# Two-step software pipeline for the attention loop, with pool sizes rebalanced

A Trainium2 kernel in Tile, reviewed for correctness before it was run.

## The reference

~~~python
import numpy as np
import jax
import jax.numpy as jnp
def _softmax(x, axis=-1):
    return jax.nn.softmax(x, axis=axis)
def _gelu(x):
    return jax.nn.gelu(x, approximate=True)
def _silu(x):
    return jax.nn.silu(x)
def _sigmoid(x):
    return jax.nn.sigmoid(x)
def _layernorm(x, axis=-1, eps=1e-5):
    m = jnp.mean(x, axis=axis, keepdims=True)
    v = jnp.var(x, axis=axis, keepdims=True)
    return (x - m) / jnp.sqrt(v + eps)
def _scatter_add(tgt, idx, src, axis=0):
    return tgt.at[idx].add(src)
def _segment_sum(src, seg, n):
    return jax.ops.segment_sum(src, seg, n)
kernel_name = 'mk_adj_resnorm_d2_adj_256_a046ff'
def setup_inputs(seed: int = 0):
    np.random.seed(seed)
    _w = jnp.asarray
    def _rec_inputs():
        import jax
        import jax.numpy as jnp
        _gk = jax.random.key(seed)
        x = -0.0003929 + 0.9999 * jax.random.normal(jax.random.fold_in(_gk, 1), (16, 1024, 256), jnp.float32)
        _w = (1.0 + jnp.arange(1024, dtype=jnp.float32)) ** -0.5
        _w = _w / _w.mean()
        _pij = jnp.clip(0.03125 * _w[:, None] * _w[None, :], 0.0, 1.0)
        _a = jax.random.uniform(jax.random.fold_in(_gk, 2), (1024, 1024)) < _pij
        _a = jnp.logical_or(_a, jnp.swapaxes(_a, -1, -2))
        _a = jnp.logical_or(_a, jnp.eye(1024, dtype=bool))
        _af = _a.astype(jnp.float32)
        _af = _af * jax.random.uniform(jax.random.fold_in(_gk, 3), (1024, 1024), jnp.float32, 0.05, 1)
        adj = _af
        return x, adj
    x, adj = _rec_inputs()
    def _L0_gnn_setup():
        import jax, jax.numpy as jnp
        import numpy as np
        EPS = 1e-05
        def _batchnorm(x, gamma, beta):
            mu = jnp.mean(x, axis=0)
            var = jnp.var(x, axis=0)
            return (x - mu) * jax.lax.rsqrt(var + EPS) * gamma + beta
        key = jax.random.key(seed)
        ks = jax.random.split(key, 4)
        b, n, d, h, o = (32, 2048, 256, 512, 256)
        features = jax.random.normal(ks[0], (b, n, d), dtype=jnp.float32)
        A = jax.random.uniform(ks[1], (n, n), dtype=jnp.float32)
        lim1 = float(np.sqrt(6.0 / (d + h)))
        W1 = jax.random.uniform(ks[2], (h, d), minval=-lim1, maxval=lim1, dtype=jnp.float32)
        b1 = jnp.zeros((h,), jnp.float32)
        lim2 = float(np.sqrt(6.0 / (h + o)))
        W2 = jax.random.uniform(ks[3], (o, h), minval=-lim2, maxval=lim2, dtype=jnp.float32)
        b2 = jnp.zeros((o,), jnp.float32)
        g1 = jnp.ones((h,), jnp.float32)
        be1 = jnp.zeros((h,), jnp.float32)
        g2 = jnp.ones((o,), jnp.float32)
        be2 = jnp.zeros((o,), jnp.float32)
        return {'features': features, 'A': A, 'W1': W1, 'b1': b1, 'g1': g1, 'be1': be1, 'W2': W2, 'b2': b2, 'g2': g2, 'be2': be2}
    _L0_gnn_all = _L0_gnn_setup()
    _L0_gnn_in = {k: v for k, v in _L0_gnn_all.items() if k in ('W1', 'b1', 'g1', 'be1', 'W2', 'b2', 'g2', 'be2', )}
    del _L0_gnn_all
    def _L1_gnn_setup():
        import jax, jax.numpy as jnp
        import numpy as np
        HEADS = 4
        key = jax.random.key(seed)
        k1, k2, k3 = jax.random.split(key, 3)
        B, N, C = (16, 1024, 256)
        x = jax.random.normal(k1, (B, N, C), dtype=jnp.float32)
        para = jnp.ones((1, C, 32, 32), dtype=jnp.float32)
        adj = jax.random.normal(k2, (N, N), dtype=jnp.float32)
        kv_w = jax.random.normal(k3, (C, 2 * C), dtype=jnp.float32) * 0.02
        return {'x': x, 'para': para, 'adj': adj, 'kv_w': kv_w}
    _L1_gnn_all = _L1_gnn_setup()
    _L1_gnn_in = {k: v for k, v in _L1_gnn_all.items() if k in ('para', 'kv_w', )}
    del _L1_gnn_all
    return {
        "x": x,
        "adj": adj,
        "L0_gnn_W1": _L0_gnn_in["W1"],
        "L0_gnn_b1": _L0_gnn_in["b1"],
        "L0_gnn_g1": _L0_gnn_in["g1"],
        "L0_gnn_be1": _L0_gnn_in["be1"],
        "L0_gnn_W2": _L0_gnn_in["W2"],
        "L0_gnn_b2": _L0_gnn_in["b2"],
        "L0_gnn_g2": _L0_gnn_in["g2"],
        "L0_gnn_be2": _L0_gnn_in["be2"],
        "L1_gnn_para": _L1_gnn_in["para"],
        "L1_gnn_kv_w": _L1_gnn_in["kv_w"],
    }
def reference(x, adj, L0_gnn_W1, L0_gnn_b1, L0_gnn_g1, L0_gnn_be1, L0_gnn_W2, L0_gnn_b2, L0_gnn_g2, L0_gnn_be2, L1_gnn_para, L1_gnn_kv_w):
    import jax
    import jax.numpy as jnp
    def _L0_gnn_ref(features, A, W1, b1, g1, be1, W2, b2, g2, be2):
        import jax, jax.numpy as jnp
        import numpy as np
        EPS = 1e-05
        def _batchnorm(x, gamma, beta):
            mu = jnp.mean(x, axis=0)
            var = jnp.var(x, axis=0)
            return (x - mu) * jax.lax.rsqrt(var + EPS) * gamma + beta
        b, n, d = features.shape
        A_norm = A + jnp.eye(n, dtype=A.dtype)
        deg = jnp.sum(A_norm, axis=0) + jnp.sum(A_norm, axis=1) - jnp.diagonal(A_norm)
        dinv = jax.lax.rsqrt(deg)
        A_hat = A_norm * dinv[:, None] * dinv[None, :]
        agg = jnp.einsum('nm,bmd->bnd', A_hat, features)
        x = agg.reshape(-1, d)
        h = jax.nn.relu(_batchnorm(x @ W1.T + b1, g1, be1))
        out = h @ W2.T + b2
        out = _batchnorm(out, g2, be2)
        return out.reshape(b, n, -1)
    def _L1_gnn_ref(x, para, adj, kv_w):
        import jax, jax.numpy as jnp
        import numpy as np
        HEADS = 4
        B, N, C = x.shape
        h = HEADS
        hd = C // h
        fea = jnp.transpose(x, (0, 2, 1))
        c_adj = jnp.mean(fea, axis=1)
        diff = c_adj[:, None, :] - c_adj[:, :, None]
        A = jnp.abs(jnp.abs(jax.nn.sigmoid(diff) - 0.5) - 0.5) * 2.0
        A_s = (A + jnp.transpose(A, (0, 2, 1))) * 0.5
        Wg = adj[None, :, :] * A_s
        g = jnp.einsum('bcn,bnm->bcm', fea, Wg)
        g = jax.nn.relu(g * para.reshape(1, C, N))
        q = jnp.transpose(g, (0, 2, 1)).reshape(B, N, h, hd).transpose(0, 2, 1, 3)
        kv = (x @ kv_w).reshape(B, N, 2, h, hd).transpose(2, 0, 3, 1, 4)
        k, v = (kv[0], kv[1])
        scale = (1.0 + 1e-06) / (np.sqrt(hd) + 1e-06)
        attn = jax.nn.softmax(jnp.einsum('bhnd,bhmd->bhnm', q, k) * scale, axis=-1)
        out = jnp.einsum('bhnm,bhmd->bhnd', attn, v)
        return out.transpose(0, 2, 1, 3).reshape(B, N, C)
    x = _layernorm(x + _L0_gnn_ref(x, adj, L0_gnn_W1, L0_gnn_b1, L0_gnn_g1, L0_gnn_be1, L0_gnn_W2, L0_gnn_b2, L0_gnn_g2, L0_gnn_be2), axis=-1)
    x = _layernorm(x + _L1_gnn_ref(x, L1_gnn_para, adj, L1_gnn_kv_w), axis=-1)
    return x
~~~

## The kernel before

This version passed the check below.

~~~python
from contextlib import ExitStack
import concourse.bass as bass
import concourse.tile as tile
from concourse import mybir
from concourse.bass import ts
from concourse.masks import make_identity
from concourse._compat import with_exitstack
F32 = mybir.dt.float32
AF = mybir.ActivationFunctionType
OP = mybir.AluOpType
AX = mybir.AxisListType
PSUM = bass.MemoryType.PSUM
DRAM = bass.MemoryType.DRAM
P = 128
EPS = 1e-5
HEADS = 4
@with_exitstack
def gnn_norm_attention_kernel(
    ctx: ExitStack,
    tc: tile.TileContext,
    x: bass.AP,
    adj: bass.AP,
    W1: bass.AP,
    b1: bass.AP,
    g1: bass.AP,
    be1: bass.AP,
    W2: bass.AP,
    b2: bass.AP,
    g2: bass.AP,
    be2: bass.AP,
    para: bass.AP,
    kv_w: bass.AP,
    out: bass.AP,
):
    nc = tc.nc
    B, N, C = x.shape
    H = W1.shape[0]
    NT = N // P
    CT = C // P
    HT = H // P
    FB = 512
    NH = N // FB
    HD = C // HEADS
    scale = (1.0 + 1e-6) / (HD**0.5 + 1e-6)
    const = ctx.enter_context(tc.tile_pool(name="const", bufs=1))
    dram = ctx.enter_context(tc.tile_pool(name="dram", bufs=1, space=DRAM))
    ctx.enter_context(tc.manual_schedule())
    ident = const.tile([P, P], F32, name="ident")
    make_identity(nc, ident)
    ones = const.tile([P, 1], F32, name="ones")
    nc.vector.memset(ones, 1.0)
    mhalf = const.tile([P, NT], F32, name="mhalf")
    nc.vector.memset(mhalf, -0.5)
    def rsqrt(dst, src, add):
        n = src.shape[1]
        if add:
            nc.gpsimd.tensor_scalar(dst, src, add, None, op0=OP.add)
            src = dst
        nc.gpsimd.tensor_tensor(dst, src, mhalf[:, :n], OP.pow)
    def load_vec(src, n, name):
        t = const.tile([P, n], F32, name=name)
        with nc.allow_non_contiguous_dma(reason="a few hundred numbers"):
            nc.sync.dma_start(t, src.rearrange("(c p) -> p c", p=P))
        return t
    yT_all = dram.tile([B, P, CT, N], F32, name="yT")
    yT_dram = [yT_all[b] for b in range(B)]
    s2 = const.tile([P, CT], F32, name="s2")
    t2 = const.tile([P, CT], F32, name="t2")
    with ExitStack() as l0:
        w0 = l0.enter_context(tc.tile_pool(name="w0", bufs=1))
        hp = l0.enter_context(tc.tile_pool(name="hp", bufs=12))
        W1T = w0.tile([P, CT, H], F32, name="W1T")
        W2T = w0.tile([P, HT, C], F32, name="W2T")
        st1 = w0.tile([P, HT, B * NH, 6], F32, name="st1")
        units = [(b, h) for b in range(B) for h in range(NH)]
        KEEP = 8
        h_dram = [dram.tile([P, HT, FB], F32, name=f"h{u}") for u in range(len(units) - KEEP)]
        hT = {}
        st2 = w0.tile([P, CT, B * NH, 6], F32, name="st2")
        aggT = []
        def bn_affine(st, n, g, be, bias, s, t, add_bias, name):
            mv = w0.tile([P, n, 2], F32, name=f"mv_{name}")
            for c in range(n):
                nc.vector.bn_aggr(mv[:, c, :], st[:, c].rearrange("p k s -> p (k s)"))
            mu = w0.tile([P, n], F32, name=f"mu_{name}")
            if add_bias:
                nc.vector.tensor_add(mu, mv[:, :, 0], bias)
                nc.vector.tensor_sub(mu, bias, mu)
            else:
                nc.vector.tensor_scalar_mul(mu, mv[:, :, 0], -1.0)
            var = w0.tile([P, n], F32, name=f"var_{name}")
            nc.vector.tensor_copy(var, mv[:, :, 1])
            rs = w0.tile([P, n], F32, name=f"rs_{name}")
            rsqrt(rs, var, EPS)
            nc.vector.tensor_mul(s, rs, g)
            nc.vector.tensor_mul(mu, mu, s)
            nc.vector.tensor_add(t, mu, be)
        with ExitStack() as ph1:
            ahp = ph1.enter_context(tc.tile_pool(name="ahp", bufs=1))
            xp = ph1.enter_context(tc.tile_pool(name="xp", bufs=2))
            aggp = ph1.enter_context(tc.tile_pool(name="aggp", bufs=2))
            ps = ph1.enter_context(tc.tile_pool(name="ps1", bufs=4, space=PSUM))
            adj_r = adj.rearrange("(c p) m -> p c m", p=P)
            A = []
            for i in range(0, NT, 2):
                t = hp.tile([P, 2, N], F32, tag="h", name=f"A{i}")
                nc.sync.dma_start(t, adj_r[:, i : i + 2, :])
                A += [t[:, 0, :], t[:, 1, :]]
            xts = {}
            def load_x(b):
                if b < B:
                    xts[b] = xp.tile([P, NT, C], F32, tag="x", name=f"x{b}")
                    nc.sync.dma_start(xts[b], x[b].rearrange("(c p) d -> p c d", p=P))
            w1n = xp.tile([P, HT, C], F32, tag="w1n", bufs=1, name="w1n")
            nc.sync.dma_start(w1n, W1.rearrange("(c p) d -> p c d", p=P))
            w2n = xp.tile([P, CT, H], F32, tag="w2n", bufs=1, name="w2n")
            nc.sync.dma_start(w2n, W2.rearrange("(c p) d -> p c d", p=P))
            load_x(0)
            b1t, g1t, be1t = (load_vec(v, HT, n) for v, n in ((b1, "b1t"), (g1, "g1t"), (be1, "be1t")))
            b2t, g2t, be2t = (load_vec(v, CT, n) for v, n in ((b2, "b2t"), (g2, "g2t"), (be2, "be2t")))
            load_x(1)
            deg = w0.tile([P, NT], F32, name="deg")
            diag = w0.tile([P, NT], F32, name="diag")
            scr = w0.tile([P, P], F32, name="scr")
            for i in range(NT):
                blk = A[i][:, ts(i, P)]
                nc.vector.tensor_add(blk, blk, ident)
                nc.vector.tensor_reduce(deg[:, i : i + 1], A[i], AX.X, OP.add)
                nc.vector.scalar_tensor_tensor(
                    scr, blk, 1.0, ident, op0=OP.mult, op1=OP.mult, accum_out=diag[:, i : i + 1]
                )
            for c in range(HT):
                p = ps.tile([P, FB], F32, tag="a", name="pw1")
                for k in range(CT):
                    nc.tensor.transpose(p[:, ts(k, P)], w1n[:, c, ts(k, P)], ident)
                nc.scalar.copy(W1T[:, :, ts(c, P)], p[:, :C].rearrange("p (k f) -> p k f", k=CT))
            for c in range(CT):
                p = ps.tile([P, FB], F32, tag="a", name="pw2")
                for k in range(HT):
                    nc.tensor.transpose(p[:, ts(k, P)], w2n[:, c, ts(k, P)], ident)
                nc.scalar.copy(W2T[:, :, ts(c, P)], p.rearrange("p (k f) -> p k f", k=HT))
            pd = ps.tile([P, FB], F32, tag="a", name="pd")
            for j in range(NT):
                for i in range(NT):
                    nc.tensor.matmul(
                        pd[:, j : j + 1], A[i][:, ts(j, P)], ones, start=(i == 0), stop=(i == NT - 1)
                    )
            nc.vector.tensor_add(deg, deg, pd[:, :NT])
            nc.vector.tensor_sub(deg, deg, diag)
            dinv = w0.tile([P, NT], F32, name="dinv")
            rsqrt(dinv, deg, 0.0)
            AhT = ahp.tile([P, NT, N], F32, name="AhT")
            for i in range(NT):
                nc.vector.tensor_scalar_mul(A[i], A[i], dinv[:, i : i + 1])
            for j in range(NT):
                for h in range(NH):
                    p = ps.tile([P, FB], F32, tag="a", name="pat")
                    for k in range(FB // P):
                        i = h * (FB // P) + k
                        nc.tensor.transpose(p[:, ts(k, P)], A[i][:, ts(j, P)], ident)
                    if h % 2:
                        nc.vector.tensor_scalar_mul(AhT[:, j, ts(h, FB)], p, dinv[:, j : j + 1])
                    else:
                        nc.scalar.mul(AhT[:, j, ts(h, FB)], p, dinv[:, j : j + 1])
            def aggregate(b):
                aggT.append(aggp.tile([P, CT, N], F32, tag="agg", name=f"agg{b}"))
                for c in range(CT):
                    for h in range(NH):
                        p = ps.tile([P, FB], F32, tag="a", name="pa")
                        for k in range(NT):
                            nc.tensor.matmul(
                                p,
                                xts[b][:, k, ts(c, P)],
                                AhT[:, k, ts(h, FB)],
                                start=(k == 0),
                                stop=(k == NT - 1),
                            )
                        nc.scalar.copy(aggT[b][:, c, ts(h, FB)], p)
                load_x(b + 2)
            def hidden(b, h, f):
                p = ps.tile([P, FB], F32, tag="h", name="ph")
                for k in range(CT):
                    nc.tensor.matmul(
                        p,
                        W1T[:, k, ts(f, P)],
                        aggT[b][:, k, ts(h, FB)],
                        start=(k == 0),
                        stop=(k == CT - 1),
                    )
                return p
            for b in range(B + 1):
                if b < B:
                    aggregate(b)
                if b > 0:
                    for h in range(NH):
                        u = (b - 1) * NH + h
                        hT[u] = hp.tile([P, HT, FB], F32, tag="h", name=f"hT{u}")
                        for f in range(HT):
                            p = hidden(b - 1, h, f)
                            nc.scalar.copy(hT[u][:, f, :], p)
                            nc.vector.bn_stats(st1[:, f, u, :], p)
                        if u < len(units) - KEEP:
                            nc.sync.dma_start(h_dram[u], hT.pop(u))
        s1 = w0.tile([P, HT], F32, name="s1")
        t1 = w0.tile([P, HT], F32, name="t1")
        bn_affine(st1, HT, g1t, be1t, b1t, s1, t1, True, "bn1")
        with ExitStack() as ph2:
            yp = ph2.enter_context(tc.tile_pool(name="yp", bufs=3))
            ps = ph2.enter_context(tc.tile_pool(name="ps2", bufs=4, space=PSUM))
            order = list(range(len(units) - KEEP, len(units))) + list(range(len(units) - KEEP))
            def fetch(u):
                hT[u] = hp.tile([P, HT, FB], F32, tag="h", name=f"hL{u}")
                nc.sync.dma_start(hT[u], h_dram[u])
            def first(u):
                for f in range(HT):
                    nc.scalar.activation(
                        hT[u][:, f, :], hT[u][:, f, :], AF.Relu, bias=t1[:, f : f + 1], scale=s1[:, f : f + 1]
                    )
            def second(u):
                b, h = units[u]
                y = yp.tile([P, CT, FB], F32, tag="y", name=f"y{u}")
                for c in range(CT):
                    p = ps.tile([P, FB], F32, tag="a", name="po")
                    for k in range(HT):
                        nc.tensor.matmul(
                            p, W2T[:, k, ts(c, P)], hT[u][:, k, :], start=(k == 0), stop=(k == HT - 1)
                        )
                    nc.vector.tensor_scalar(y[:, c, :], p, b2t[:, c : c + 1], None, op0=OP.add)
                    nc.vector.bn_stats(st2[:, c, b * NH + h, :], y[:, c, :])
                nc.sync.dma_start(yT_dram[b][:, :, ts(h, FB)], y)
                hT.pop(u)
            AHEAD = 4
            for u in order[KEEP : KEEP + AHEAD]:
                fetch(u)
            for k in range(len(units) + 1):
                if k < len(units):
                    first(order[k])
                if k > 0:
                    second(order[k - 1])
                    if KEEP + AHEAD + k - 1 < len(units):
                        fetch(order[KEEP + AHEAD + k - 1])
        bn_affine(st2, CT, g2t, be2t, None, s2, t2, False, "bn2")
    NP = HEADS // 2
    den_lo, den_hi = 1e-20, 1e30
    keep = ctx.enter_context(tc.tile_pool(name="keep", bufs=1))
    RD = keep.tile([P, B * NT, HEADS], F32, name="RD")
    ones32 = keep.tile([P, 32], F32, name="ones32")
    nc.vector.memset(ones32, 1.0)
    ones64 = None
    kvw = keep.tile([P, CT, 2 * C], F32, name="kvw")
    para_sb = keep.tile([P, CT, N], F32, name="para_sb")
    adj_sb = keep.tile([P, NT, N], F32, name="adj_sb")
    def load_weights():
        nc.sync.dma_start(kvw, kv_w.rearrange("(c p) f -> p c f", p=P))
        for i in range(0, NT, 2):
            nc.sync.dma_start(
                adj_sb[:, i : i + 2, :], adj[i * P : (i + 2) * P, :].rearrange("(c p) m -> p c m", p=P)
            )
        nc.sync.dma_start(para_sb, para.rearrange("o (c p) h w -> p c (o h w)", p=P))
    def ln_stats(sm, r, name):
        st = sm.tile([P, 6], F32, tag="st", name=f"st_{name}")
        nc.vector.bn_stats(st, r)
        mv = sm.tile([P, 2], F32, tag="mv", name=f"mv_{name}")
        nc.vector.bn_aggr(mv, st)
        rs = sm.tile([P, 1], F32, tag="rs", name=f"rs_{name}")
        rsqrt(rs, mv[:, 1:2], EPS)
        return mv, rs
    def ln_apply(dst, r, mv, rs):
        nc.vector.tensor_scalar(dst, r, mv[:, 0:1], rs, op0=OP.subtract, op1=OP.mult)
    def fast():
      with ExitStack() as fx:
        pool = lambda name, bufs, **k: fx.enter_context(tc.tile_pool(name=name, bufs=bufs, **k))
        ldp = pool("ldp", 3)
        x1p = pool("x1p", 21)
        x1Tp = pool("x1Tp", 1)
        crp = pool("crp", 1)
        wgp = pool("wgp", NT)
        kp = pool("kp", 2 * CT)
        qp = pool("qp", CT + 1)
        vp = pool("vp", 2)
        ep = pool("ep", 5)
        accp = pool("accp", 3)
        otp = pool("otp", 3)
        sm = pool("sm", 4)
        rp = pool("rp", 4)
        ps_s = pool("ps_s", 2, space=PSUM)
        ps_o = pool("ps_o", 1, space=PSUM)
        ps_t = pool("ps_t", 3, space=PSUM)
        yts, xrs, x1s, x1Ts, css, crows, mvs, wgs = {}, {}, {}, {}, {}, {}, {}, {}
        kTs, qTs, vs, S, E, ACC, O, OT, DT = {}, {}, {}, {}, {}, {}, {}, {}, {}
        pg = {}
        def load(b, j):
            yts[b, j] = ldp.tile([P, CT, P], F32, tag="yt", name=f"yt{b}_{j}")
            nc.sync.dma_start(yts[b, j], yT_dram[b][:, :, ts(j, P)])
            xrs[b, j] = ldp.tile([P, C], F32, tag="xr", name=f"xr{b}_{j}")
            nc.sync.dma_start(xrs[b, j], x[b, ts(j, P), :])
        def bn2(b, j):
            for c in range(CT):
                t = yts[b, j][:, c, :]
                nc.vector.tensor_scalar(t, t, s2[:, c : c + 1], t2[:, c : c + 1], op0=OP.mult, op1=OP.add)
        def begin(b):
            x1Ts[b] = x1Tp.tile([P, CT, N], F32, tag="x1T", name=f"x1T_{b}")
            css[b] = sm.tile([P, NT], F32, tag="cs", name=f"cs_{b}")
        def ln1_a(b, j):
            p = ps_t.tile([P, FB], F32, tag="t", name="py")
            for c in range(CT):
                nc.tensor.transpose(p[:, ts(c, P)], yts[b, j][:, c, :], ident)
            x1s[b, j] = x1p.tile([P, C], F32, tag="x1", name=f"x1_{b}_{j}")
            nc.vector.tensor_add(x1s[b, j], p[:, :C], xrs[b, j])
            mvs[b, j] = ln_stats(sm, x1s[b, j], f"a{b}_{j}")
        def ln1_b(b, j):
            r = x1s[b, j]
            ln_apply(r, r, *mvs.pop((b, j)))
            nc.vector.tensor_reduce(css[b][:, j : j + 1], r, AX.X, OP.add)
        def x1_t(b, j):
            p = ps_t.tile([P, FB], F32, tag="t", name="px")
            for c in range(CT):
                nc.tensor.transpose(p[:, ts(c, P)], x1s[b, j][:, ts(c, P)], ident)
            nc.scalar.copy(x1Ts[b][:, :, ts(j, P)], p[:, :C].rearrange("p (c n) -> p c n", c=CT))
        def crow(b):
            nc.vector.tensor_scalar_mul(css[b], css[b], 1.0 / C)
            crows[b] = crp.tile([P, N], F32, tag="crow", name=f"crow_{b}")
            for h in range(NH):
                p = ps_t.tile([P, FB], F32, tag="t", name="pc")
                for k in range(FB // P):
                    j = h * (FB // P) + k
                    nc.tensor.transpose(p[:, ts(k, P)], css[b][:, j : j + 1].to_broadcast([P, P]), ident)
                nc.scalar.copy(crows[b][:, ts(h, FB)], p)
        def wg_a(b, i):
            t = wgp.tile([P, N], F32, tag="wg", name=f"wg_{b}_{i}")
            wgs[b, i] = t
            nc.scalar.activation(t, crows[b], AF.Abs, bias=css[b][:, i : i + 1], scale=-1.0)
            nc.scalar.activation(t, t, AF.Tanh, scale=-0.5)
        def wg_b(b, i):
            t = wgs[b, i]
            nc.vector.scalar_tensor_tensor(t, t, 1.0, adj_sb[:, i, :], op0=OP.add, op1=OP.mult)
        def keys(b, c, h):
            if h == 0:
                kTs[b, c] = kp.tile([P, N], F32, tag="kT", name=f"kT_{b}_{c}")
            p = ps_t.tile([P, FB], F32, tag="t", name="pk")
            for k in range(CT):
                nc.tensor.matmul(
                    p, kvw[:, k, ts(c, P)], x1Ts[b][:, k, ts(h, FB)], start=(k == 0), stop=(k == CT - 1)
                )
            nc.scalar.copy(kTs[b, c][:, ts(h, FB)], p)
        def values(b, j):
            if j == 0:
                vs[b] = vp.tile([P, NT, C], F32, tag="v", name=f"v_{b}")
            p = ps_t.tile([P, FB], F32, tag="t", name="pv")
            for a in range(2):
                for k in range(CT):
                    nc.tensor.matmul(
                        p[:, ts(a, C)],
                        x1Ts[b][:, k, ts(j + a, P)],
                        kvw[:, k, C:],
                        start=(k == 0),
                        stop=(k == CT - 1),
                    )
            nc.scalar.copy(vs[b][:, j : j + 2, :], p.rearrange("p (a c) -> p a c", a=2))
        def graph(b, m):
            h, c, k = m // (CT * NT), m // NT % CT, m % NT
            if k == 0:
                pg[b] = ps_t.tile([P, FB], F32, tag="t", name="pg")
                if h == 0:
                    qTs[b, c] = qp.tile([P, N], F32, tag="qT", name=f"qT_{b}_{c}")
            nc.tensor.matmul(
                pg[b], x1s[b, k][:, ts(c, P)], wgs[b, k][:, ts(h, FB)], start=(k == 0), stop=(k == NT - 1)
            )
            if k == NT - 1:
                qs = qTs[b, c][:, ts(h, FB)]
                nc.vector.tensor_mul(qs, pg[b], para_sb[:, c, ts(h, FB)])
                nc.vector.tensor_scalar(qs, qs, 0.0, scale, op0=OP.max, op1=OP.mult)
        def step(g):
            b, s = divmod(g, NS)
            hf, pair, cp = s // (NP * NT // 2), s // (NT // 2) % NP, s % (NT // 2)
            return b, hf, pair, cp
        def scores(g):
            b, hf, pair, cp = step(g)
            for a in range(2):
                cb = 2 * cp + a
                t = ps_s.tile([P, 2, FB], F32, tag="s", name=f"s{g}_{a}")
                for h in range(2):
                    nc.tensor.matmul(
                        t[:, h, :],
                        kTs[b, pair][h * HD : (h + 1) * HD, ts(cb, P)],
                        qTs[b, pair][h * HD : (h + 1) * HD, ts(hf, FB)],
                        start=True,
                        stop=True,
                    )
                S[g, a] = t
        def exps(g):
            for a in range(2):
                E[g, a] = ep.tile([P, 2, FB], F32, tag="e", name=f"e{g}_{a}")
                nc.scalar.activation(E[g, a], S.pop((g, a)), AF.Exp)
        def sums(g):
            b, hf, pair, cp = step(g)
            if cp == 0:
                ACC[b, hf, pair] = accp.tile([P, 2, FB], F32, tag="acc", name=f"acc{g}")
                nc.vector.tensor_add(ACC[b, hf, pair], E[g, 0], E[g, 1])
            else:
                for a in range(2):
                    nc.vector.tensor_add(ACC[b, hf, pair], ACC[b, hf, pair], E[g, a])
        def attend(g):
            b, hf, pair, cp = step(g)
            if cp == 0:
                O[b, hf, pair] = ps_o.tile([P, FB], F32, tag="o", name=f"o{g}")
            for a in range(2):
                cb = 2 * cp + a
                for h in range(2):
                    nc.tensor.matmul(
                        O[b, hf, pair][h * HD : (h + 1) * HD, :],
                        vs[b][:, cb, pair * P + h * HD : pair * P + (h + 1) * HD],
                        E[g, a][:, h, :],
                        start=(cb == 0),
                        stop=(cb == NT - 1),
                    )
                E.pop((g, a))
            if cp == NT // 2 - 1:
                t = otp.tile([P, FB], F32, tag=f"ot{pair}", bufs=2 - pair, name=f"ot{g}")
                nc.scalar.copy(t, O.pop((b, hf, pair)))
                OT[b, hf, pair] = t
        def dens(b, hf):
            p = ps_t.tile([P, FB], F32, tag="t", name="pd")
            for pair in range(NP):
                acc = ACC.pop((b, hf, pair))
                for h in range(2):
                    k = 32 * (2 * pair + h)
                    nc.tensor.matmul(p[k : k + 32, :], ones32, acc[:, h, :], start=True, stop=True)
            DT[b, hf] = otp.tile([P, FB], F32, tag="dt", bufs=1, name=f"dt{b}_{hf}")
            nc.scalar.copy(DT[b, hf], p)
        R = {}
        def finish_a(b, i):
            hf, k = divmod(i, FB // P)
            p = ps_t.tile([P, FB], F32, tag="t", name="pf")
            for pair in range(NP):
                nc.tensor.transpose(p[:, ts(pair, P)], OT[b, hf, pair][:, ts(k, P)], ident)
            nc.tensor.transpose(p[:, C : C + P], DT[b, hf][:, ts(k, P)], ident)
            rd = RD[:, b * NT + i, :]
            nc.vector.reciprocal(rd, p[:, C : C + P].rearrange("p (h r) -> p h r", r=32)[:, :, 0])
            r = rp.tile([P, C], F32, tag="r", name=f"r_{b}_{i}")
            nc.vector.tensor_mul(
                r.rearrange("p (h d) -> p h d", h=HEADS),
                p[:, :C].rearrange("p (h d) -> p h d", h=HEADS),
                rd.unsqueeze(2).to_broadcast([P, HEADS, HD]),
            )
            nc.vector.tensor_add(r, r, x1s.pop((b, i)))
            R[b, i] = (r, ln_stats(sm, r, f"z{b}_{i}"))
        def finish_b(b, i):
            r, mr = R.pop((b, i))
            ln_apply(r, r, *mr)
            nc.sync.dma_start(out[b, ts(i, P), :], r)
        NS = NT // 2 * NP * NH
        at = {}
        def put(w, s, f, *a):
            at.setdefault(w * NS + s, []).append((f, a))
        for b in range(B):
            put(b - 2, 4, begin, b)
            for j in range(NT):
                put(b - 2, 3 + j, load, b, j)
                put(b - 2, 4 + j, bn2, b, j)
                put(b - 2, 5 + j, ln1_a, b, j)
                put(b - 2, 6 + j, ln1_b, b, j)
                put(b - 2, 7 + j, x1_t, b, j)
            put(b - 2, 7 + NT, crow, b)
            for i in range(NT):
                put(b - 2, 8 + NT + i, wg_a, b, i)
                put(b - 2, 8 + NT + i, wg_b, b, i)
            n = 0
            kv = [(keys, (b, c, h)) for c in range(CT) for h in range(NH)]
            kv += [(values, (b, j)) for j in range(0, NT, 2)]
            for n, (f, a) in enumerate(kv):
                put(b - 1, n * 5 // len(kv), f, *a)
            ng = CT * NH * NT
            for m in range(ng):
                put(b - 1, 6 + m * 10 // ng, graph, b, m)
            for i in range(NT):
                hf = i // (FB // P)
                s = (hf + 1) * (NS // NH)
                if i % (FB // P) == 0:
                    put(b, s, dens, b, hf)
                put(b, s + 1 + i % (FB // P), finish_a, b, i)
                put(b, s + 2 + i % (FB // P), finish_b, b, i)
        last = max(at)
        nsteps = B * NS
        load_weights_at = -2 * NS + 3
        for g in range(min(at), max(last, nsteps - 1) + 1):
            if 0 <= g + 1 < nsteps:
                scores(g + 1)
                exps(g + 1)
            if 0 <= g < nsteps:
                sums(g)
            for f, a in at.get(g, []):
                f(*a)
            if g == load_weights_at:
                load_weights()
            if 0 <= g < nsteps:
                attend(g)
    fast()
    with ExitStack() as cx:
        sm = cx.enter_context(tc.tile_pool(name="smc", bufs=1))
        psc = cx.enter_context(tc.tile_pool(name="psc", bufs=1, space=PSUM))
        flat = RD.rearrange("p a h -> p (a h)")
        mm = sm.tile([P, 4], F32, name="mm")
        nc.vector.tensor_reduce(mm[:, 0:1], flat, AX.X, OP.max)
        nc.vector.tensor_reduce(mm[:, 1:2], flat, AX.X, OP.min)
        nc.vector.tensor_scalar(mm[:, 2:3], mm[:, 0:1], 1.0 / den_lo, None, op0=OP.is_le)
        nc.vector.tensor_scalar(mm[:, 3:4], mm[:, 1:2], 1.0 / den_hi, None, op0=OP.is_ge)
        pf = psc.tile([1, 2], F32, name="pflag")
        nc.tensor.matmul(pf, ones, mm[:, 2:4], start=True, stop=True)
        fl = sm.tile([1, 2], F32, name="fl")
        nc.vector.tensor_copy(fl, pf)
        bad = sm.tile([1, 1], F32, name="bad")
        nc.vector.tensor_add(bad, fl[:, 0:1], fl[:, 1:2])
        badi = sm.tile([1, 1], mybir.dt.int32, name="badi")
        nc.vector.tensor_scalar(badi, bad, -1.0, 2.0 * P, op0=OP.mult, op1=OP.add)
        flag = nc.values_load(badi[0:1, 0:1], min_val=0, max_val=2 * P, skip_runtime_bounds_check_because="a count of up to 256")
    def general(b):
      with ExitStack() as gx:
        one = gx.enter_context(tc.tile_pool(name="one", bufs=1))
        two = gx.enter_context(tc.tile_pool(name="two", bufs=2))
        sm = gx.enter_context(tc.tile_pool(name="smg", bufs=2))
        ps_s = gx.enter_context(tc.tile_pool(name="gs", bufs=1, space=PSUM))
        ps_t = gx.enter_context(tc.tile_pool(name="gt", bufs=2, space=PSUM))
        ps_o = gx.enter_context(tc.tile_pool(name="go", bufs=1, space=PSUM))
        yt = one.tile([P, CT, N], F32, name="g_yt")
        nc.sync.dma_start(yt, yT_all[bass.ds(b, 1)].rearrange("o p c n -> p (o c) n"))
        x1 = one.tile([P, NT, C], F32, name="g_x1")
        nc.sync.dma_start(x1, x[bass.ds(b, 1)].rearrange("o (c p) d -> p (o c) d", p=P))
        x1T = one.tile([P, CT, N], F32, name="g_x1T")
        cs = one.tile([P, NT], F32, name="g_cs")
        for c in range(CT):
            nc.vector.tensor_scalar(
                yt[:, c, :], yt[:, c, :], s2[:, c : c + 1], t2[:, c : c + 1], op0=OP.mult, op1=OP.add
            )
        for j in range(NT):
            r = x1[:, j, :]
            p = ps_t.tile([P, FB], F32, tag="t", name="g_py")
            for c in range(CT):
                nc.tensor.transpose(p[:, ts(c, P)], yt[:, c, ts(j, P)], ident)
            nc.vector.tensor_add(r, p[:, :C], r)
            ln_apply(r, r, *ln_stats(sm, r, f"g{j}"))
            nc.vector.tensor_reduce(cs[:, j : j + 1], r, AX.X, OP.add)
            p = ps_t.tile([P, FB], F32, tag="t", name="g_px")
            for c in range(CT):
                nc.tensor.transpose(p[:, ts(c, P)], r[:, ts(c, P)], ident)
            nc.scalar.copy(x1T[:, :, ts(j, P)], p[:, :C].rearrange("p (c n) -> p c n", c=CT))
        nc.vector.tensor_scalar_mul(cs, cs, 1.0 / C)
        crow = one.tile([P, N], F32, name="g_crow")
        for j in range(NT):
            p = ps_t.tile([P, FB], F32, tag="t", name="g_pc")
            nc.tensor.transpose(p[:, :P], cs[:, j : j + 1].to_broadcast([P, P]), ident)
            nc.scalar.copy(crow[:, ts(j, P)], p[:, :P])
        wg = one.tile([P, NT, N], F32, name="g_wg")
        for i in range(NT):
            t = wg[:, i, :]
            nc.scalar.activation(t, crow, AF.Abs, bias=cs[:, i : i + 1], scale=-1.0)
            nc.scalar.activation(t, t, AF.Tanh, scale=-0.5)
            nc.vector.scalar_tensor_tensor(t, t, 1.0, adj_sb[:, i, :], op0=OP.add, op1=OP.mult)
        kT = one.tile([P, CT, N], F32, name="g_kT")
        qT = one.tile([P, CT, N], F32, name="g_qT")
        v = one.tile([P, NT, C], F32, name="g_v")
        for c in range(CT):
            for h in range(NH):
                p = ps_t.tile([P, FB], F32, tag="t", name="g_pk")
                for k in range(CT):
                    nc.tensor.matmul(
                        p, kvw[:, k, ts(c, P)], x1T[:, k, ts(h, FB)], start=(k == 0), stop=(k == CT - 1)
                    )
                nc.scalar.copy(kT[:, c, ts(h, FB)], p)
                p = ps_t.tile([P, FB], F32, tag="t", name="g_pg")
                for k in range(NT):
                    nc.tensor.matmul(
                        p, x1[:, k, ts(c, P)], wg[:, k, ts(h, FB)], start=(k == 0), stop=(k == NT - 1)
                    )
                qs = qT[:, c, ts(h, FB)]
                nc.vector.tensor_mul(qs, p, para_sb[:, c, ts(h, FB)])
                nc.vector.tensor_scalar(qs, qs, 0.0, scale, op0=OP.max, op1=OP.mult)
        for j in range(NT):
            p = ps_t.tile([P, FB], F32, tag="t", name="g_pv")
            for k in range(CT):
                nc.tensor.matmul(p[:, :C], x1T[:, k, ts(j, P)], kvw[:, k, C:], start=(k == 0), stop=(k == CT - 1))
            nc.scalar.copy(v[:, j, :], p[:, :C])
        for i in range(NT):
            o = ps_o.tile([P, C], F32, tag="o", name="g_o")
            den = sm.tile([P, HEADS], F32, tag="den", name="g_den")
            for h in range(HEADS):
                p0 = (h % 2) * HD
                s = ps_s.tile([P, N], F32, tag="s", name="g_s")
                for m in range(NH):
                    nc.tensor.matmul(
                        s[:, ts(m, FB)],
                        qT[p0 : p0 + HD, h // 2, ts(i, P)],
                        kT[p0 : p0 + HD, h // 2, ts(m, FB)],
                        start=True,
                        stop=True,
                    )
                nm = sm.tile([P, 1], F32, tag="nm", name="g_nm")
                nc.vector.reduce_max(nm, s, AX.X, negate=True)
                e = two.tile([P, N], F32, tag="e", name="g_e")
                nc.scalar.activation(e, s, AF.Exp, bias=nm, scale=1.0, accum_out=den[:, h : h + 1])
                et = two.tile([P, N], F32, tag="et", name="g_et")
                for m in range(NH):
                    p = ps_t.tile([P, FB], F32, tag="t", name="g_pe")
                    for k in range(FB // P):
                        nc.tensor.transpose(p[:, ts(k, P)], e[:, ts(m * (FB // P) + k, P)], ident)
                    nc.vector.tensor_copy(et[:, ts(m, FB)], p)
                for k in range(NT):
                    nc.tensor.matmul(
                        o[:, ts(h, HD)], et[:, ts(k, P)], v[:, k, ts(h, HD)], start=(k == 0), stop=(k == NT - 1)
                    )
            nc.vector.reciprocal(den, den)
            r = two.tile([P, C], F32, tag="r", name="g_r")
            for h in range(HEADS):
                nc.vector.scalar_tensor_tensor(
                    r[:, ts(h, HD)], o[:, ts(h, HD)], den[:, h : h + 1], x1[:, i, ts(h, HD)], op0=OP.mult, op1=OP.add
                )
            ln_apply(r, r, *ln_stats(sm, r, f"gz{i}"))
            nc.sync.dma_start(out[bass.ds(b, 1), ts(i, P), :].rearrange("o p c -> p (o c)"), r)
    with tc.If(flag > 0):
        with tc.For_i(0, B, 1) as b:
            general(b)
_INS = [
    "x",
    "adj",
    "L0_gnn_W1",
    "L0_gnn_b1",
    "L0_gnn_g1",
    "L0_gnn_be1",
    "L0_gnn_W2",
    "L0_gnn_b2",
    "L0_gnn_g2",
    "L0_gnn_be2",
    "L1_gnn_para",
    "L1_gnn_kv_w",
]
_OUTS = [((16, 1024, 256), "float32")]
def kernel(**inputs):
    import numpy as _np
    import concourse.bacc as _bacc
    import concourse.tile as _tile
    from concourse import mybir as _mybir
    from concourse.bass_utils import run_bass_kernel_spmd as _run
    nc = _bacc.Bacc("TRN2", target_bir_lowering=False, num_devices=1)
    arrays, args = {}, []
    for name in _INS:
        a = _np.ascontiguousarray(inputs[name])
        arrays[f"in_{name}_dram"] = a
        args.append(
            nc.dram_tensor(f"in_{name}_dram", a.shape, _mybir.dt.from_np(a.dtype), kind="ExternalInput").ap()
        )
    for i, (shape, dtype) in enumerate(_OUTS):
        dt = _mybir.dt.from_np(_np.dtype(dtype))
        args.append(nc.dram_tensor(f"out_{i}_dram", shape, dt, kind="ExternalOutput").ap())
    with _tile.TileContext(nc) as tc:
        gnn_norm_attention_kernel(tc, *args)
    r = _run(nc, [arrays], core_ids=[0])
    got = tuple(r.results[0][f"out_{i}_dram"] for i in range(len(_OUTS)))
    return got[0]
~~~

## The change

The attention loop now walks two steps at a time, so that the value matmuls of two steps run back to back. The scores and exponentials of the next two steps are issued around the side work of the current pair. Three steps of exponentials share a pool of six buffers. The 4 KiB per partition for the extra buffer comes from one buffer less in each of the load, `x1` and result pools.

~~~diff
--- before.py
+++ after.py
@@ -269,21 +269,21 @@
         nc.vector.tensor_scalar(dst, r, mv[:, 0:1], rs, op0=OP.subtract, op1=OP.mult)
     def fast():
       with ExitStack() as fx:
         pool = lambda name, bufs, **k: fx.enter_context(tc.tile_pool(name=name, bufs=bufs, **k))
-        ldp = pool("ldp", 3)
-        x1p = pool("x1p", 21)
+        ldp = pool("ldp", 2)
+        x1p = pool("x1p", 20)
         x1Tp = pool("x1Tp", 1)
         crp = pool("crp", 1)
         wgp = pool("wgp", NT)
         kp = pool("kp", 2 * CT)
         qp = pool("qp", CT + 1)
         vp = pool("vp", 2)
-        ep = pool("ep", 5)
+        ep = pool("ep", 6)
         accp = pool("accp", 3)
         otp = pool("otp", 3)
         sm = pool("sm", 4)
-        rp = pool("rp", 4)
+        rp = pool("rp", 3)
         ps_s = pool("ps_s", 2, space=PSUM)
         ps_o = pool("ps_o", 1, space=PSUM)
         ps_t = pool("ps_t", 3, space=PSUM)
         yts, xrs, x1s, x1Ts, css, crows, mvs, wgs = {}, {}, {}, {}, {}, {}, {}, {}
@@ -479,23 +479,27 @@
                 if i % (FB // P) == 0:
                     put(b, s, dens, b, hf)
                 put(b, s + 1 + i % (FB // P), finish_a, b, i)
                 put(b, s + 2 + i % (FB // P), finish_b, b, i)
-        last = max(at)
         nsteps = B * NS
         load_weights_at = -2 * NS + 3
-        for g in range(min(at), max(last, nsteps - 1) + 1):
-            if 0 <= g + 1 < nsteps:
-                scores(g + 1)
-                exps(g + 1)
-            if 0 <= g < nsteps:
-                sums(g)
-            for f, a in at.get(g, []):
-                f(*a)
-            if g == load_weights_at:
-                load_weights()
-            if 0 <= g < nsteps:
-                attend(g)
+        for g in range(min(at) // 2 * 2, max(max(at), nsteps - 1) + 1, 2):
+            both = [k for k in (g, g + 1) if 0 <= k < nsteps]
+            if 0 <= g + 2 < nsteps:
+                scores(g + 2)
+                exps(g + 2)
+            for k in (g, g + 1):
+                if k in both:
+                    sums(k)
+                for f, a in at.get(k, []):
+                    f(*a)
+                if k == load_weights_at:
+                    load_weights()
+            if 0 <= g + 3 < nsteps:
+                scores(g + 3)
+                exps(g + 3)
+            for k in both:
+                attend(k)
     fast()
     with ExitStack() as cx:
         sm = cx.enter_context(tc.tile_pool(name="smc", bufs=1))
         psc = cx.enter_context(tc.tile_pool(name="psc", bufs=1, space=PSUM))
~~~

## The check

The check is the build for the chip, then a run in the instruction-level simulator with its race detector on. The run must end, and the outputs must be finite and agree with the reference within bounds. The ways it can end:

A. it passes
B. a data race: two accesses to the same memory (SBUF, PSUM or DRAM) that nothing orders, a PSUM bank conflict among them
C. a semaphore race: a wait that different increments can meet, or an increment or clear that is not ordered with a wait and can change what the wait sees
D. deadlock or hang: instructions wait on each other for ever, whether the build finds the cycle, the simulator stops, or the run times out
E. NaN or inf turns up in an output or on the way
F. wrong values: finite, but they differ from the reference by more than the check allows
G. a read of memory that was never written or still holds another tile's data, or an access out of bounds
H. the build refuses the kernel: no space, an operand or instruction that the hardware rules do not allow, or a check of the builder such as low-precision accumulation
I. the chip stops the program with an error

## The review, before the run

Constants: NT=8, CT=2, NH=2, NP=2, NS=16, nsteps=256. Program order for an even `g` is now `scores/exps(g+2)`, then `sums(g)`, `at[g]`, `sums(g+1)`, `at[g+1]`, then `scores/exps(g+3)`, `attend(g)`, `attend(g+1)`.

**Loop cover.** `min(at)` is -29, so the loop starts at -30, and `load_weights_at` = -29 is reached. `g=-2` emits steps 0 and 1, and `g=252` emits 254 and 255, each step once. `max(at)` is 261, and the last pair is 260/261. Safe.

**E tiles, `ep` = 6 (least trust).** When `exps(g+3)` is traced, E[g], E[g+1] and E[g+2] are live, which is six tiles. Two more are asked for before `attend(g)` in the text. By whole-program order eight would be needed, so the question is whether the engines form a cycle.
- ACT: `exps(g+3)`, a=0, waits for E[g,0], which `sums(g)` (DVE) and the a=0 matmuls of `attend(g)` (PE) release.
- PE: `scores(g+3)` stands before `attend(g)`. Its two `ps_s` slots need only `exps(g+2)`, which is earlier on ACT.
- `exps(g+2)` takes the slots of E[g-1], released by `attend(g-1)` in the previous pair.
- `attend(g)` at cp=0 needs the `ps_o` slot. The `nc.scalar.copy(t, O.pop(...))` that frees it stands before `exps(g+2)` on ACT.

PE therefore reaches `attend(g)` without `exps(g+3)`, and ACT resumes. With five slots, `exps(g+2)`, a=1, would wait for E[g,0] while `scores(g+3)`, a=1, waited for that exponential. That is a real cycle, so six is the exact minimum. The remaining risk is `manual_schedule()`: if it fixes one global order instead of an order per engine, the build finds no free slot here.

**x1, 20 slots.** At step 16b+8 the live tiles are 8+8+4 = 20. At 16b+9, `finish_a(b,0)` is listed before `ln1_a(b+2,4)`, because `put` runs with ascending b. Both use DVE, so the slot is freed first. Exact, and safe.

**Load tiles, 2 slots.** Within a step the order is `ln1_a(j-2)`, `bn2(j-1)`, `load(j)`, so two are live. Safe.

**Result tiles, 3 slots.** `finish_b(i-1)` precedes `finish_a(i)`. One is being computed while at most two drain by DMA. Safe.

**ACC, 3 slots.** `sums(8)` opens the third, then `dens` at step 8 frees two. `sums(7)` lies in the previous pair. The same holds at step 16. Safe.

**OT and DT.** `attend(7)` is in pair (6,7) and `finish_a` starts at step 9. `attend(15)` is in pair (14,15), with readers from 17. `ot0` holds at most two, and `ot1` one (last read at 12, next write at 15). `dt` is written at 8 and 16 and read at 9–12 and 17–20. Moving `at[g+1]` ahead of `attend(g)` breaks none of these.

**q, k, v.** `scores(16b)` now comes at 16b-2. Its q half is finished by relative step 8 of the previous window, and its keys by step 1. The last half, m=24..31, ends at step 15 and is first read by `scores(12)`. The `qp` slot for q[b+1,1] is written at step 10, after `scores(11)` in pair (8,9). k[b-1] is last read by `scores(16b-1)`, before the keys at 16b. v[b-1] is last read by `attend(16b-1)`, before `values` at 16b+2. Safe.

**PSUM.** `ps_s` takes 4 banks, `ps_o` 1 and `ps_t` 3, eight in all. The two heads of O share a bank but lie in different quadrants. The Trainium skill's page on PSUM says a starting matmul clears written-bits only over the quadrants it writes, so the two groups stay apart. The open `pg` group keeps its own bank, and the order of side work is unchanged.

**Space.** `ep` adds 4 KiB. `ldp` gives back 2 KiB, `x1p` 1 KiB and `rp` 1 KiB. The net change is zero against a version that fitted.

**Numerics.** The order of additions into ACC and O is unchanged, and the softmax range flag is untouched. No new uninitialised read appears.

Chances: A 0.61, B 0.02, C 0.01, D 0.30, E 0.01, F 0.01, G 0.01, H 0.02, I 0.01.

Forecast: A

## The result

The version passed the check. It also gave the right result on a Trainium2 chip.

## An earlier try

An earlier version of this change deadlocked:

~~~text
DeadlockException: Deadlock detected!
Tile xr2_6_3479 (needed by I-3480, InstDMACopy from kernel.py::296) is waiting for a slot of tag 'xr' of pool 'ldp' (bufs=2); all of that tag's slots are held by xr2_4_3380, xr2_5_3450.
Tile x1_2_4_3466 (needed by I-3467, InstTensorTensor from kernel.py::309) is waiting for a slot of tag 'x1' of pool 'x1p' (bufs=20); all of that tag's slots are held by x1_0_0_2568, x1_0_1_2588, x1_0_2_2612, x1_0_3_2636, x1_0_4_2660, x1_0_5_2684, x1_0_6_2708, x1_0_7_2728, x1_1_0_2843, x1_1_1_2873, x1_1_2_2904, x1_1_3_2935, x1_1_4_2962, x1_1_5_2991, x1_1_6_3020, x1_1_7_3043, x1_2_0_3273, x1_2_1_3334, x1_2_2_3367, x1_2_3_3437.
Tile px_3532 (needed by I-3533, InstMatmult from kernel.py::318) is waiting for a slot of tag 't' of pool 'ps_t' (bufs=3); all of that tag's slots are held by pf_3512, pg_3424, py_3463.
If the tiles on a line above must be live at the same time, raise bufs= for their tag or give some of them another tag.
  line 658, in kernel: with _tile.TileContext(nc) as tc:
~~~

From that version to this one:

~~~diff
--- before.py
+++ after.py
@@ -478,8 +478,8 @@
                 s = (hf + 1) * (NS // NH)
                 if i % (FB // P) == 0:
                     put(b, s, dens, b, hf)
-                put(b, s + 2 + i % (FB // P), finish_a, b, i)
-                put(b, s + 3 + i % (FB // P), finish_b, b, i)
+                put(b, s + 1 + i % (FB // P), finish_a, b, i)
+                put(b, s + 2 + i % (FB // P), finish_b, b, i)
         nsteps = B * NS
         load_weights_at = -2 * NS + 3
         for g in range(min(at) // 2 * 2, max(max(at), nsteps - 1) + 1, 2):
~~~

## Which parts matter

Each of these was run through the same check:

- the change without its part at lines 273 to 274 (from `ldp = pool("ldp", 3)`) of the kernel before: was refused by the build ("ValueError: Not enough space for pool "rp" with 3 kb per partition, max_allocated=0 in MemoryType.SB. There was 1.40625 kb per partition left /   Pool allocated at kernel.py:272 /   line 659, in kernel: gnn_norm_attention_kernel(tc, *args)")
- the change without its part at lines 281 to 281 (from `ep = pool("ep", 5)`) of the kernel before: deadlocked ("DeadlockException: Deadlock detected! / Tile yt2_2_3284 (needed by I-3285, InstDMACopy from kernel.py::294) is waiting for a slot of tag 'yt' of pool 'ldp' (bufs=2); all of that tag's slots are held by yt2_0_3210, yt2_1_3260. / Tile e2_1_3118 (needed by I-3119, InstActivation from kernel.py::394) is waiting for a slot of tag 'e' of pool 'ep' (bufs=5); all of that tag's slots are held by e0_0_3070, e0_1_3072, e1_0_3106, e1_1_3108, e2_0_3116.")
- the change without its part at lines 285 to 285 (from `rp = pool("rp", 4)`) of the kernel before: passed the check

## Why

The riskiest thing here is slot supply: the pair loop asks for new tiles before the text reaches the code that frees old ones.

**Order of work.** The review's open question was whether `manual_schedule()` fixes one global order. Two messages answer it. In the earlier try, `pf_3512` holds a slot while the lower-numbered `x1_2_4_3466` still waits. In the run with `ep = pool("ep", 5)`, `yt2_0_3210` holds a slot while `e2_1_3118` waits. Later work on one engine can therefore pass a stopped instruction on another.

**`ep`, six buffers.** In the pair g=0 the code order is `exps(2)`, side work, `scores(3)`, `exps(3)`, `attend(0)`. With six slots, E[0], E[1] and E[2] all fit, so `exps(2)` finishes and ACT goes on to the side copies. PE then passes `scores(3)` and reaches `attend(0)`, which frees the slots that `exps(3)` needs.

With five slots the run deadlocked. The holders e0_0, e0_1, e1_0, e1_1 and e2_0 come first in code, then the waiter `e2_1_3118`. E[0] is released only after `attend(0)`, later still. `e2_1` thus waits for e0_0, and PE cannot reach `attend(0)`.

Two PE stops are possible by the code. The steps 0 and 1 bring four `keys` calls for three `ps_t` slots, and their copies stand on ACT behind `exps(2)`. After them, `scores(3)` a=1 needs the `ps_s` slot that `exps(2)` a=1 frees. The message as printed names neither, so that link is inferred. The `yt2_2` wait is most likely a consequence: `wg_b` on DVE needs `wg_a`, which stands on ACT behind the stopped exponential.

**`x1p`, twenty buffers.** At step 9, `finish_a(0,0)` and `ln1_a(2,4)` fall together. `put` appends in ascending b, so `x1s.pop((b, i))` and its add come first on DVE and free a slot.

The earlier try had `put(b, s + 2 + i % (FB // P), finish_a, b, i)`, which moves `finish_a(0,0)` to step 10. Its holders, 8 of batch 0, 8 of batch 1 and 4 of batch 2, come first in code. The waiter `x1_2_4_3466` follows, and the release comes after the waiter on the same engine. It waits for ever. `xr2_6` waits for `xr2_4`, whose reader is the stopped `ln1_a(2,4)`. `px_3532` waits behind three `ps_t` slots, one of them `py_3463`. One step in the schedule decides between deadlock and pass.

**`ldp`, two buffers.** At step 9 the list holds `ln1_a(2,4)`, `bn2(2,5)`, `load(2,6)` in that order; `ln1_a(2,4)`, which releases the slot of tile 4, does not need tile 6, so the load of tile 6 only waits for it. Swapping that order is not run.

**`qp`, three buffers.** `graph` writes q[b+1,1] first at step 10. The old q[b,0] is last read by `scores(11)`, issued in the pair (8,9). A write one step earlier would come before `scores(11)` in code; not run.

**Space.** With `ldp` and `x1p` at 3 and 21, the build refused `rp`: 3 kb wanted, 1.40625 kb left. The two cuts return 3 KiB. With `rp` left at 4 the check passed, so that cut is not needed.

**What is not settled.** The `ldp` and `x1p` cuts were removed only together, so the need for each alone is not shown. No run shows whether the pairing makes the kernel faster.

## On a chip

The result states that this version also gave the right output on a Trainium2 chip, so the pass is not the only evidence. No timing and no repeated chip runs are shown, so speed and run-to-run stability stay open.

## The review in hindsight

The forecast was right. The step that decided it was the walk over the E tiles: it counted six live tiles and eight wanted in text order, and then followed PE to `attend(g)` without needing `exps(g+3)`. Its claim that six is "the exact minimum" was borne out by the run with five. The remark that `finish_a(b,0)` stands before `ln1_a(b+2,4)` because `put` runs with ascending b is the condition that the earlier try broke.

Two points were less exact. For five slots it named `scores(g+3)`, a=1, as the PE stop. In the pair g=0, four `keys` calls come before `scores(3)`, with three `ps_t` slots and copies behind `exps(2)` on ACT, so by the code the fourth `pk` stops first. The conclusion does not change.

The space paragraph found the change to be zero in total, which is correct, but did not ask whether every cut was necessary. The run with `rp` at 4 passed.

The 0.30 left on D rested mainly on whether `manual_schedule()` fixes a global order. No line of the code closes that doubt. The deadlock messages do.

## What to carry to other kernels

When a loop is unrolled by pairs and work is issued ahead, count for each pool the tiles live at every request, then find on which engine the release stands. A slot that is freed later in the text is harmless only if the releasing engine can reach the release without the waiter. Where a pool is exact, check the order within a step as well: moving `finish_a` by one step was enough to deadlock. Under `manual_schedule()`, text order across engines does not settle the question; follow the order on each engine and the waits between engines.
